# A change to a kernel

A Trainium2 kernel in raw Bass. Each change is traced through the code before it is run; then its result is given, and at the end why.

## The inputs

From the reference program:

~~~python
kernel_name = 'mk_conv_preact_d2_conv_nchw128_68fb1d'
~~~

The reference program's inputs, by name, type and shape:

~~~text
x: float32 [4, 128, 128, 128]
L0_conv_ln_w: float32 [128]
L0_conv_ln_b: float32 [128]
L0_conv_W_in: float32 [512, 128]
L0_conv_conv_w: float32 [256, 4]
L0_conv_conv_b: float32 [256]
L0_conv_W_xproj: float32 [40, 256]
L0_conv_W_dt: float32 [256, 8]
L0_conv_b_dt: float32 [256]
L0_conv_A_log: float32 [256, 16]
L0_conv_D: float32 [256]
L0_conv_W_out: float32 [128, 256]
L1_conv_weight: float32 [128, 1152]
L1_conv_offset_w: float32 [18, 128, 3, 3]
L1_conv_mask_w: float32 [9, 128, 3, 3]
~~~

## The kernel

This version passes the check below. Parts that the changes do not touch are left out, as marked.

~~~python
from contextlib import ExitStack
import numpy as np
import concourse.bass as bass
from concourse import mybir
F32 = mybir.dt.float32
I32 = mybir.dt.int32
U32 = mybir.dt.uint32
ALU = mybir.AluOpType
ACT = mybir.ActivationFunctionType
P = 128
NB, C, H, W = 4, 128, 128, 128
L = H * W
DI, NH = 256, 2
NS, R = 16, 8
KC = 4
XR = R + 2 * NS
T = 512
NJ = L // T
ROWS = T // W
GN = 4
NG = NS // GN
EPS = 1e-5
KK = 9
NO = 3 * KK
TW = W + 3
LO, HI = -2.0, 128.0
def wait(eng, sem, value):
    if not isinstance(value, int) or value > 0:
        eng.wait_ge(sem, value)
def build(nc, A, out):
    x_img = A["x"].rearrange("b c h w -> b c (h w)")
    out_img = out.rearrange("b c h w -> b c (h w)")
    x1_dram = nc.dram_tensor("x1_dram", (NB, C, L), F32).ap()
    bc_dram = nc.dram_tensor("bc_dram", (NB, 2, NS, T), F32).ap()
    g_dram = nc.dram_tensor("g_dram", (NB, C, (H + 2) * W), F32).ap()
    table = nc.dram_tensor("table", (NB * TW * TW, 4 * C), F32).ap()
    with ExitStack() as keep:
        def kept(name, shape, dt=F32):
            return keep.enter_context(nc.sbuf_tensor(name, shape, dt))
        K = {
            "ident": kept("ident", [P, P]),
            "group_mean": kept("group_mean", [P, P]),
            "eps": kept("eps", [P, 1]),
            "affine1": kept("affine1", [P, 2, NB]),
            "affine2": kept("affine2", [P, 2, NB]),
            "stats2": kept("stats2", [P, NB, NJ * 6]),
        }
        with ExitStack() as layer0:
            def held(name, shape, dt=F32):
                return layer0.enter_context(nc.sbuf_tensor(name, shape, dt))
            M = {
                "center": held("center", [P, P]),
                "center_b": held("center_b", [P, NB, P]),
                "shift_b": held("shift_b", [P, NB]),
                "mean_all": held("mean_all", [P, P]),
# ... lines 56 to 66 stand in the diff
            mamba_block(nc, x_img, x1_dram, bc_dram, K, M)
        gn2_block(nc, K, g_dram, table)
        table_block(nc, K, x1_dram, g_dram, table)
        deform_block(nc, A, K, x1_dram, g_dram, table, out_img)
class Names:
    def __init__(self, nc, ctx):
        self.nc, self.ctx = nc, ctx
    def sem(self, name):
        return self.ctx.enter_context(self.nc.semaphore(name))
    def sb(self, name, shape, dt=F32):
        return self.ctx.enter_context(self.nc.sbuf_tensor(name, shape, dt))
    def ps(self, name, shape):
        return self.ctx.enter_context(self.nc.psum_tensor(name, shape, F32))
def affine_pe(pe, K, mv, psum, mv_ready, spread_ready, mean_out, var_out):
    pe.wait_ge(mv_ready, 1)
    pe.matmul(psum[:, 0:NB], K["group_mean"][:, :], mv[:, :, 0], start=True, stop=True).then_inc(mean_out, 1)
    pe.wait_ge(spread_ready, 1)
    pe.matmul(psum[:, NB:2 * NB], K["group_mean"][:, :], mv[:, :, 1], start=True, stop=True).then_inc(var_out, 1)
def affine_dve(dve, link, mv, psum, tmp, affine, mv_ready, spread_ready, mean_out, root_ready):
    dve.wait_ge(mean_out, 1)
    link(dve.tensor_copy(tmp[:, 0, :], psum[:, 0:NB]))
    link(dve.tensor_tensor(tmp[:, 1, :], mv[:, :, 0], tmp[:, 0, :], ALU.subtract))
    link(dve.tensor_tensor(tmp[:, 1, :], tmp[:, 1, :], tmp[:, 1, :], ALU.mult))
    dve.tensor_tensor(mv[:, :, 1], mv[:, :, 1], tmp[:, 1, :], ALU.add).then_inc(spread_ready, 1)
    dve.wait_ge(root_ready, 1)
    link(dve.reciprocal(affine[:, 0, :], tmp[:, 2, :]))
    link(dve.tensor_tensor(tmp[:, 1, :], tmp[:, 0, :], affine[:, 0, :], ALU.mult))
    link(dve.tensor_scalar(affine[:, 1, :], tmp[:, 1, :], -1.0, None, ALU.mult))
def gn1_block(nc, A, x_img, K, M):
    XT = 4 * T
    with ExitStack() as ctx:
        n = Names(nc, ctx)
        xin = n.sb("gn1_x", [P, NB, XT])
        stats = n.sb("gn1_stats", [P, NB, NJ * 6])
        mv = n.sb("gn1_mv", [P, NB, 2])
        tmp = n.sb("gn1_tmp", [P, 3, NB])
        a_log = n.sb("a_log", [P, NH, NS])
# ... lines 104 to 110 stand in the diff
        loaded = [n.sem(f"gn1_loaded{b}") for b in range(NB)]
        weights = n.sem("weights_loaded")
        stats_done = n.sem("gn1_stats_done")
        mv_ready, spread_ready = n.sem("gn1_mv_ready"), n.sem("gn1_spread_ready")
        mean_out, var_out, root_ready = n.sem("gn1_mean_out"), n.sem("gn1_var_out"), n.sem("gn1_root")
        affine_ready, bias_out, shift_out = n.sem("gn1_affine"), n.sem("bias_out"), n.sem("shift_out")
        exp_ready, chain = n.sem("a_exp_ready"), n.sem("gn1_chain")
        block = ctx.enter_context(nc.Block())
        loads = [(K["ident"][:, :], A["ident"]), (K["group_mean"][:, :], A["group_mean"]),
                 (M["center"][:, :], A["center"]), (M["mean_all"][:, :], A["mean_all"]),
                 (w_raw[:, :], A["w_in"]), (M["w_x"][:, :, :], A["w_x"].rearrange("(h p) m -> p h m", p=P)),
                 (M["w_dt"][:, :], A["w_dt"]), (M["w_out"][:, :, :], A["w_out"].rearrange("(h p) m -> p h m", p=P)),
                 (M["vecs"][:, :, 0:1], A["conv_b"].rearrange("(h p o) -> p h o", p=P, o=1)),
                 (M["vecs"][:, :, 1:2], A["b_dt"].rearrange("(h p o) -> p h o", p=P, o=1)),
                 (a_log[:, :, :], A["a_log"].rearrange("(h p) m -> p h m", p=P)),
# ... lines 126 to 132 stand in the diff
            for b in range(NB):
                sp.dma_start(xin[:, b, :], x_img[b, :, 0:XT]).then_inc(loaded[b], 16)
            with sp.Fori(1, NL) as j:
                for b in range(NB):
                    sp.wait_ge(stats_done, j * NB + (b + 1 - NB))
                    sp.dma_start(xin[:, b, :], x_img[b, :, bass.ds(j * XT, XT)]).then_inc(loaded[b], 16)
        @block.scalar
        def _(act):
            with nc.allow_non_contiguous_dma(reason="vectors, once"):
                for dst, src in loads:
                    act.dma_start(dst, src).then_inc(weights, 16)
            act.wait_ge(weights, 16 * len(loads))
            nc.scalar.activation(M["a_neg"][:, :, :], a_log[:, :, :], ACT.Exp).then_inc(exp_ready, 1)
            act.wait_ge(var_out, 1)
            nc.scalar.activation(tmp[:, 2, :], psum[:, NB:2 * NB], ACT.Sqrt, bias=K["eps"][:, :]).then_inc(root_ready, 1)
        @block.tensor
        def _(pe):
            pe.wait_ge(weights, 16 * len(loads))
            affine_pe(pe, K, mv, psum, mv_ready, spread_ready, mean_out, var_out)
            for m in range(4):
                last = pe.matmul(bias_psum[:, m:m + 1], w_raw[:, m * P:(m + 1) * P], ln_wb[:, 1:2],
                                 start=True, stop=True)
            last.then_inc(bias_out, 1)
            pe.wait_ge(affine_ready, 1)
            pe.matmul(shift_psum[:, 0:NB], M["center"][:, :], K["affine1"][:, 1, :], start=True, stop=True)\
                .then_inc(shift_out, 1)
        @block.vector
        def _(dve):
            count = [0]
            def link(ins):
                count[0] += 1
                ins.then_inc(chain, 1)
                dve.wait_ge(chain, count[0])
            link(dve.memset(K["eps"][:, :], EPS))
            def chunk(j):
                for b in range(NB):
                    dve.wait_ge(loaded[b], j * 16 + 16)
                    for q in range(XT // T):
                        at = (j * (XT // T) + q) * 6
                        where = slice(at, at + 6) if isinstance(at, int) else bass.ds(at, 6)
                        last = dve.bn_stats(stats[:, b, where], xin[:, b, q * T:(q + 1) * T])
                    last.then_inc(stats_done, 1)
            for j in range(NL):
                chunk(j)
            dve.wait_ge(stats_done, NL * NB)
            for b in range(NB):
                last = dve.bn_aggr(mv[:, b, :], stats[:, b, :])
            link(last)
            dve.wait_ge(weights, 16 * len(loads))
            dve.sem_inc(mv_ready, 1)
            affine_dve(dve, link, mv, psum, tmp, K["affine1"], mv_ready, spread_ready, mean_out, root_ready)
            dve.sem_inc(affine_ready, 1)
            for b in range(NB):
                dve.tensor_scalar(M["center_b"][:, b, :], M["center"][:, :], K["affine1"][:, 0, b:b + 1], None, ALU.mult)
            dve.tensor_scalar(M["w_in"][:, :], w_raw[:, :], ln_wb[:, 0:1], None, ALU.mult)
# ... lines 188 to 194 stand in the diff
            dve.tensor_copy(M["bias_in"][:, :], bias_psum[:, 0:4])
            dve.wait_ge(shift_out, 1)
            link(dve.tensor_copy(M["shift_b"][:, :], shift_psum[:, 0:NB]))
def mamba_block(nc, x_img, x1_dram, bc_dram, K, M):
    RA, RD, RH, RP = 2, 2, 4, 4
    FS = 11
    with ExitStack() as ctx:
# ... lines 202 to 213 stand in the diff
        soft = n.sb("soft_tail", [P, NH, T])
        relu = n.sb("soft_relu", [P, NH, T])
        Bb = n.sb("B_rows", [P, NS, T])
        Cb = n.sb("C_rows", [P, NS, T])
        dbu = n.sb("dBu", [P, RD, NH, T])
        hs = n.sb("states", [P, RH, NH, T])
        pr = n.sb("states_C", [P, RP, NH, T])
        carry = n.sb("carry", [P, NB, NS, NH])
        yg = n.sb("y_gated", [P, NH, T])
        dA = n.ps("dA", [P, RA, NH, T])
        y = n.ps("y", [P, NH, T])
        front = n.ps("front", [P, 2, T])
        x_loaded = [n.sem(f"x_loaded{b}") for b in range(NB)]
        x1_stored = [n.sem(f"x1_stored{b}") for b in range(NB)]
        bc_stored = n.sem("bc_stored")
        b_landed = [n.sem(f"b_landed{g}") for g in range(NG)]
        c_landed = [n.sem(f"c_landed{g}") for g in range(NG)]
        init_done = n.sem("init_done")
        pe_front = n.sem("pe_front")
        act_front = n.sem("act_front")
        rstd_ready = n.sem("rstd_ready")
        xn_ready = n.sem("xn_ready")
        soft_ready = n.sem("soft_ready")
        delta_ready = n.sem("delta_ready")
        du_ready = n.sem("du_ready")
        dA_ready = n.sem("dA_ready")
        dbu_made = n.sem("dbu_made")
        scanned = n.sem("scanned")
# ... lines 242 to 247 stand in the diff
        x1_counted = n.sem("x1_counted")
        soft_steps = n.sem("soft_steps")
        sp_pause = n.sem("sp_pause")
        dve_pause = n.sem("dve_pause")
        block = ctx.enter_context(nc.Block())
        def px(j):
            return slice(j * T, (j + 1) * T) if isinstance(j, int) else bass.ds(j * T, T)
        def later(j, b, k):
            return (j + (b + k) // NB, (b + k) % NB) if (b + k) // NB else (j, b + k)
        def schedule(eng, prologue, iteration):
            prologue()
            with eng.Fori(0, NJ - 1) as j:
                iteration(j, False)
            iteration(NJ - 1, True)
        @block.sync
        def _(sp):
            def load_x(j, b):
                sp.dma_start(xt[:, b, :], x_img[b, :, px(j)]).then_inc(x_loaded[b], 16)
            def move_bc(j, b):
                U = j * NB + b
                sp.wait_ge(act_front, U * FS + 10)
                sp.dma_start(bc_dram[b].rearrange("s n t -> (s n) t"), xdbl[R:XR, :]).then_inc(bc_stored, 16)
                sp.wait_ge(bc_stored, U * 16 + 16)
                sp.sem_inc(sp_pause, 1)
                for g in range(NG):
                    for s, dst, sem, made in ((0, Bb, b_landed, dbu_made), (1, Cb, c_landed, p_made)):
                        sp.wait_ge(made, U * NS + GN * (g + 1))
                        rows = bc_dram[b, s, g * GN:(g + 1) * GN, :]
                        sp.dma_start(dst[:, g * GN:(g + 1) * GN, :],
                                     rows.unsqueeze(0).to_broadcast([P, GN, T])).then_inc(sem[g], 16)
            def after_tail(j, b, last):
                U = j * NB + b
                sp.wait_ge(x1_added, U + 3)
                sp.dma_start(x1_dram[b, :, px(j)], xt[:, b, :]).then_inc(x1_stored[b], 16)
                if not last:
                    sp.wait_ge(x1_counted, U + 1)
                    sp.wait_ge(x1_stored[b], j * 16 + 16)
                    load_x(j + 1, b)
            def prologue():
                for b in range(NB):
                    load_x(0, b)
                move_bc(0, 0)
            def iteration(j, last):
                for b in range(NB):
                    if b > 0:
                        after_tail(j, b - 1, last)
                    if not (last and b == NB - 1):
                        move_bc(*later(j, b, 1))
                after_tail(j, NB - 1, last)
                if last:
                    for b in range(NB):
                        sp.wait_ge(x1_stored[b], 16 * NJ)
            schedule(sp, prologue, iteration)
        @block.scalar
        def _(act):
            def part_a(j, b, stage):
                V = j * NB + b
                if stage == 0:
                    act.wait_ge(pe_front, V * FS + 1)
                    nc.scalar.activation(sq[:, :], front[:, 0, :], ACT.Square, bias=M["shift_b"][:, b:b + 1])\
# ... lines 308 to 346 stand in the diff
                    nc.scalar.activation(soft[:, :, :], soft[:, :, :], ACT.Ln, bias=1.0).then_inc(soft_ready, 1)
            def keep(j, b, m):
                idx = (j * NB + b) * NS + m
                act.wait_ge(scanned, idx + 3)
                nc.scalar.activation(carry[:, b, m, :], hs[:, m % RH, :, T - 1], ACT.Copy).then_inc(h_kept, 1)
            def step(j, b, m):
                idx = (j * NB + b) * NS + m
                if m == 0:
                    act.wait_ge(delta_ready, j * NB + b + 1)
                act.wait_ge(scanned, idx + 1)
                for h in range(NH):
                    last = nc.scalar.activation(dA[:, m % RA, h, :], delta[:, b % 2, h, :], ACT.Exp,
                                                scale=M["a_neg"][:, h, m:m + 1])
                last.then_inc(dA_ready, 1)
            def prologue():
# ... lines 362 to 374 stand in the diff
                        if m >= 2:
                            keep(j, b, m - 2)
# ... lines 377 to 386 stand in the diff
        @block.gpsimd
        def _(pool):
            def step(j, b, m):
                U = j * NB + b
                if m == 0:
                    pool.wait_ge(du_ready, U + 1)
                if m % GN == 0:
                    pool.wait_ge(b_landed[m // GN], U * 16 + 16)
# ... lines 395 to 406 stand in the diff
            def stage(j, b, k):
                V, s = j * NB + b, b % 2
                if k == 0:
                    pe.wait_ge(x_loaded[b], j * 16 + 16)
                    pe.wait_ge(act_front, V * FS + 1)
                    last = pe.matmul(front[:, 0, :], M["center_b"][:, b, :], xt[:, b, :], start=True, stop=True)
                elif k == 1:
                    pe.wait_ge(act_front, V * FS + 2)
                    last = pe.matmul(front[:, 1, :], M["mean_all"][:, :], sq[:, :], start=True, stop=True)
                elif k in (2, 3, 4, 5):
                    if k == 2:
# ... lines 418 to 430 stand in the diff
                elif k == 8:
                    pe.wait_ge(act_front, V * FS + 9)
                    for h in range(NH):
                        last = pe.matmul(front[0:XR, 0, :], M["w_x"][:, h, :], u[:, s, h, :],
                                         start=h == 0, stop=h == NH - 1)
                else:
                    h = k - 9
                    pe.wait_ge(act_front, V * FS + 10)
                    last = pe.matmul(front[:, k % 2, :], M["w_dt"][:, h * P:(h + 1) * P], xdbl[0:R, :],
                                     start=True, stop=True)
                last.then_inc(pe_front, 1)
            def tail(j, b, bank_free):
                U = j * NB + b
                pe.wait_ge(gated, U + 2)
                pe.wait_ge(*bank_free)
# ... lines 446 to 486 stand in the diff
            def norm(j, b):
                V = j * NB + b
                dve.wait_ge(rstd_ready, V + 1)
                dve.scalar_tensor_tensor(out=xn[:, :], in0=front[:, 0, :], scalar=M["shift_b"][:, b:b + 1],
                                         in1=rstd[:, :], op0=ALU.add, op1=ALU.mult).then_inc(xn_ready, 1)
            def deltas(j, b):
# ... lines 493 to 500 stand in the diff
                dve.wait_ge(dbu_made, idx + NS + 1)
                dve.wait_ge(h_kept, idx + 1)
                for h in range(NH):
                    last = dve.tensor_tensor_scan(hs[:, m % RH, h, :], dA[:, m % RA, h, :], dbu[:, m % RD, h, :],
                                                  carry[:, b, m, h:h + 1], ALU.mult, ALU.add)
                last.then_inc(scanned, 1)
            def times_c(j, b, m):
                U = j * NB + b
                if m % GN == 0:
                    dve.wait_ge(c_landed[m // GN], U * 16 + 16)
                dve.wait_ge(scanned, U * NS + m + 3)
                dve.wait_ge(p_used, U * NS + m + 1)
                dve.tensor_tensor(pr[:, m % RP, :, :], hs[:, m % RH, :, :], Cb[:, m:m + 1, :].to_broadcast([P, NH, T]),
                                  ALU.mult).then_inc(p_made, 1)
# ... lines 515 to 521 stand in the diff
                dve.tensor_tensor(xt[:, b, :], xt[:, b, :], front[:, 1, :], ALU.add).then_inc(x1_added, 1)
                dve.wait_ge(x1_added, U + 3)
                dve.sem_inc(dve_pause, 1)
                where = slice(j * 6, j * 6 + 6) if isinstance(j, int) else bass.ds(j * 6, 6)
                dve.bn_stats(K["stats2"][:, b, where], xt[:, b, :]).then_inc(x1_counted, 1)
            def prologue():
                dve.sem_inc(scanned, 2)
                dve.sem_inc(p_made, NS)
                dve.sem_inc(p_used, RP)
                dve.sem_inc(gated, 1)
                dve.sem_inc(x1_added, 2)
                dve.memset(carry[:, :, :, :], 0.0).then_inc(init_done, 1)
                dve.memset(xin[:, :, :, 0:KC - 1], 0.0).then_inc(init_done, 1)
                dve.wait_ge(init_done, 2)
                norm(0, 0)
                deltas(0, 0)
                norm(0, 1)
            def iteration(j, last):
                for b in range(NB):
                    for m in range(NS):
# ... lines 542 to 554 stand in the diff
                add_x(j, NB - 1)
            schedule(dve, prologue, iteration)
def gn2_block(nc, K, g_dram, table):
    FZ = 2 * TW * 4 * C // P
    with ExitStack() as ctx:
        n = Names(nc, ctx)
        mv = n.sb("gn2_mv", [P, NB, 2])
        tmp = n.sb("gn2_tmp", [P, 3, NB])
        zeros = n.sb("zeros", [P, FZ])
        psum = n.ps("gn2_psum", [P, T])
        zero_ready, zeroed = n.sem("zero_ready"), n.sem("zeroed")
        mv_ready, spread_ready = n.sem("gn2_mv_ready"), n.sem("gn2_spread_ready")
        mean_out, var_out, root_ready = n.sem("gn2_mean_out"), n.sem("gn2_var_out"), n.sem("gn2_root")
        chain = n.sem("gn2_chain")
        block = ctx.enter_context(nc.Block())
        rows = table.rearrange("(b y x) c -> b y (x c)", b=NB, y=TW)
        @block.sync
        def _(sp):
            sp.wait_ge(zero_ready, 1)
            count = 0
            for b in range(NB):
                for y in (0, TW - 2):
                    flat = rows[b, y:y + 2, :].rearrange("y (q f) -> (y q) f", q=P // 2)
                    sp.dma_start(flat, zeros[:, :]).then_inc(zeroed, 16)
                    count += 16
                for y in (0, H + 1):
                    sp.dma_start(g_dram[b, :, y * W:(y + 1) * W], zeros[:, 0:W]).then_inc(zeroed, 16)
                    count += 16
            sp.wait_ge(zeroed, count)
            for b in range(NB):
                for x in (0, TW - 2):
                    sp.dma_start(rows[b, 1:P + 1, x * 4 * C:(x + 2) * 4 * C], zeros[:, 0:8 * C]).then_inc(zeroed, 16)
                    count += 16
            sp.wait_ge(zeroed, count)
        @block.scalar
        def _(act):
            act.wait_ge(var_out, 1)
            nc.scalar.activation(tmp[:, 2, :], psum[:, NB:2 * NB], ACT.Sqrt, bias=K["eps"][:, :]).then_inc(root_ready, 1)
        @block.tensor
        def _(pe):
            affine_pe(pe, K, mv, psum, mv_ready, spread_ready, mean_out, var_out)
        @block.vector
        def _(dve):
            count = [0]
            def link(ins):
                count[0] += 1
                ins.then_inc(chain, 1)
                dve.wait_ge(chain, count[0])
            dve.memset(zeros[:, :], 0.0).then_inc(zero_ready, 1)
            for b in range(NB):
                last = dve.bn_aggr(mv[:, b, :], K["stats2"][:, b, :])
            last.then_inc(mv_ready, 1)
            affine_dve(dve, link, mv, psum, tmp, K["affine2"], mv_ready, spread_ready, mean_out, root_ready)
def table_block(nc, K, x1_dram, g_dram, table):
    with ExitStack() as ctx:
        n = Names(nc, ctx)
        xa = n.sb("x1_in", [P, 2, T])
        ga = n.sb("g_chan", [P, 2, T])
        gt = n.sb("g_pix", [P, 2, ROWS, C])
        tp = n.ps("g_turned", [P, 2, ROWS, C])
        loaded = [n.sem(f"x1_loaded{s}") for s in range(2)]
        g_stored = [n.sem(f"g_stored{s}") for s in range(2)]
        t_stored = [n.sem(f"t_stored{s}") for s in range(2)]
        g_ready, turned, copied = n.sem("g_ready"), n.sem("turned"), n.sem("copied")
        block = ctx.enter_context(nc.Block())
        spots = table.rearrange("(b y x) c -> b x y c", b=NB, y=TW)
        def schedule(eng, iteration):
            iteration(0)
            with eng.Fori(1, NJ) as j:
                iteration(j)
        def span(start, size):
            return slice(start, start + size) if isinstance(start, int) else bass.ds(start, size)
        @block.sync
        def _(sp):
            def iteration(j):
                for b in range(NB):
                    V, s = j * NB + b, b % 2
                    wait(sp, g_ready, V - 1)
                    sp.dma_start(xa[:, s, :], x1_dram[b, :, span(j * T, T)]).then_inc(loaded[s], 16)
                    sp.wait_ge(g_ready, V + 1)
# ... lines 635 to 639 left out
        def _(act):
            def iteration(j):
                for b in range(NB):
# ... lines 643 to 647 left out
                    nc.scalar.activation(ga[:, s, :], xa[:, s, :], ACT.Identity, bias=K["affine2"][:, 1, b:b + 1],
                                         scale=K["affine2"][:, 0, b:b + 1]).then_inc(g_ready, 1)
            schedule(act, iteration)
        @block.tensor
        def _(pe):
            def iteration(j):
                for b in range(NB):
# ... lines 655 to 657 left out
                    for r in range(ROWS):
                        last = pe.transpose(tp[:, s, r, :], ga[:, s, r * W:(r + 1) * W], K["ident"][:, :])
# ... lines 660 to 685 left out
def deform_block(nc, A, K, x1_dram, g_dram, table, out_img):
    RG, RS, RV, RT = 4, 2, 2, 2
    with ExitStack() as ctx:
# ... lines 689 to 727 left out
        def later(j, b, k):
            return (j + (b + k) // NB, (b + k) % NB) if (b + k) // NB else (j, b + k)
# ... lines 730 to 739 left out
        def _(sp):
# ... lines 741 to 752 left out
            def prologue():
                sp.dma_start(w_off[:, :, :], A["w_off"]).then_inc(weights, 16)
                sp.dma_start(w_tap[:, :, :], A["w_tap"]).then_inc(weights, 16)
                sp.dma_start(base[:, :, :], A["base"]).then_inc(weights, 16)
# ... lines 757 to 760 left out
            def iteration(j, first, last):
                for b in range(NB):
                    if not (first and b == 0):
                        store(*before(j, b))
                        if not (last and b == NB - 1):
                            load_x(*later(j, b, 1))
                    if not (last and b >= NB - 2):
                        sp.wait_ge(off_out, j * NB + b + 1)
                        sp.sem_inc(sp_pause, 1)
                        load_slab(*later(j, b, 2))
# ... lines 771 to 791 left out
        def _(act):
# ... lines 793 to 800 left out
            def iteration(j, first, last):
                for b in range(NB):
                    for k in range(KK):
# ... lines 804 to 808 left out
                        if k == 3 and not (last and b == NB - 1):
                            masks(*later(j, b, 1))
            schedule(act, prologue, iteration, lambda: None)
        @block.tensor
        def _(pe):
# ... lines 814 to 822 left out
            def turn(j, b, k):
# ... lines 824 to 826 left out
                for r in range(ROWS):
                    for q in range(2):
                        last = pe.matmul(vp[:, (b * KK + k) % RV, r * W:(r + 1) * W],
                                         S[:, (b * KK + k) % RS, r, q * C:(q + 1) * C], K["ident"][:, :],
# ... lines 831 to 843 left out
            def iteration(j, first, last):
                for b in range(NB):
                    for k in range(KK):
# ... lines 847 to 849 left out
                        if k == 1 and not (last and b == NB - 1):
                            offsets(*later(j, b, 1))
# ... lines 852 to 854 left out
        def _(dve):
            def positions(j, b):
# ... lines 857 to 864 left out
                link(dve.tensor_tensor(pos[:, :, :], raw, base[:, :, :], ALU.add))
# ... lines 866 to 871 left out
                link(dve.scalar_tensor_tensor(out=flat[:, :, :], in0=cell[:, :, 0:KK], scalar=float(TW),
                                              in1=cell[:, :, KK:2 * KK], op0=ALU.mult, op1=ALU.add))
                link(dve.tensor_scalar(index[:, s, :, :].rearrange("p k r -> p r k"), flat[:, :, :],
                                       float(b * TW * TW + 2 * TW + 2), None, ALU.add))
                link(dve.tensor_scalar(rest[:, :, :], frac[:, :, :], -1.0, 1.0, ALU.mult, ALU.add))
                link(dve.tensor_tensor(wy[:, 0, :, :], rest[:, :, 0:KK], mask[:, :, :], ALU.mult))
                link(dve.tensor_tensor(wy[:, 1, :, :], frac[:, :, 0:KK], mask[:, :, :], ALU.mult))
                dve.sem_inc(pos_ready, 1)
                for q in range(4):
                    side = (rest, frac)[q % 2][:, :, KK:2 * KK]
                    last = dve.tensor_tensor(wts[:, s, :, :, q].rearrange("p k r -> p r k"), wy[:, q // 2, :, :], side,
                                             ALU.mult)
                link(last)
                if b == NB - 1:
                    link(dve.tensor_scalar(base[:, :, 0:KK], base[:, :, 0:KK], float(ROWS), None, ALU.add))
# ... lines 887 to 890 left out
            def weigh(j, b, k):
# ... lines 892 to 896 left out
                dve.tensor_tensor(g, g, w, ALU.mult).then_inc(weighted, 1)
            def pair(j, b, k):
# ... lines 899 to 902 left out
                dve.tensor_tensor(S[:, (b * KK + k) % RS, :, :], g[:, :, 0:2 * C], g[:, :, 2 * C:4 * C], ALU.add)\
                    .then_inc(added, 1)
            def finish(j, b):
# ... lines 906 to 908 left out
                dve.tensor_tensor(xr[:, s, :], xr[:, s, :], acc[:, s, :], ALU.add).then_inc(finished, 1)
# ... lines 910 to 915 left out
            def iteration(j, first, last):
                for b in range(NB):
                    for k in range(KK):
# ... lines 919 to 923 left out
                        if k == 4 and not (last and b == NB - 1):
                            positions(*later(j, b, 1))
# ... lines 926 to 929 left out
def kernel(**inputs):
# ... lines 931 to 942 left out
    arrays = {
        "x": f["x"],
        "ident": eye,
# ... lines 946 to 952 left out
        "a_log": f["L0_conv_A_log"], "skip": f["L0_conv_D"], "w_out": f["L0_conv_W_out"].T,
# ... lines 954 to 962 left out
~~~

## The check

Each version is built for the chip and then run in the instruction-level simulator with its race detector on. The run must end, and the outputs must be finite and agree with the reference within bounds. A version can fail by a data race, a semaphore race, a deadlock, NaN or inf, wrong values, a read of memory that it has not written, or a refusal by the build. The simulator fills memory that was never written with NaN and refuses most reads of bytes that still belong to an earlier tile. The race detector takes semaphore waits and drains, with what follows from them, as order. Queue order serves between TensorE's matmuls and transposes, except in the row-tile case below; on another engine it does not order a compute instruction's write after an earlier compute instruction's read, whatever the distance. It also counts as data races, when nothing orders them, two engines on one PSUM bank and 32-partition quadrant, reads included; two matmuls from different row tiles of one tiling mode into one bank and quadrant; and two Pool instructions in which different Q7 cores both read or both write the same 16 partitions, the cores being counted from each operand's start partition. A wait on an engine's compute instruction covers its earlier compute instructions. Most reads of SBUF or PSUM bytes last written under another tensor's name are refused, padding included.

## Change 1, to the kernel above

~~~diff
--- before.py
+++ after.py
@@ -56,11 +56,10 @@
                 "w_in": held("w_in", [P, 2 * DI]),
                 "bias_in": held("bias_in", [P, 4]),
                 "conv_diag": held("conv_diag", [P, NH, KC, P]),
-                "skip_diag": held("skip_diag", [P, NH, P]),
                 "w_x": held("w_x", [P, NH, XR]),
                 "w_dt": held("w_dt", [R, DI]),
                 "w_out": held("w_out", [P, NH, C]),
-                "vecs": held("vecs", [P, NH, 2]),
+                "vecs": held("vecs", [P, NH, 3]),
                 "a_neg": held("a_neg", [P, NH, NS]),
             }
             gn1_block(nc, A, x_img, K, M)
@@ -104,7 +103,6 @@
         ln_wb = n.sb("ln_wb", [P, 2])
         w_raw = n.sb("w_raw", [P, 2 * DI])
         taps = n.sb("conv_taps", [P, NH, KC])
-        skip = n.sb("skip", [P, NH])
         psum = n.ps("gn1_psum", [P, T])
         bias_psum = n.ps("bias_psum", [P, T])
         shift_psum = n.ps("shift_psum", [P, T])
@@ -126,7 +124,7 @@
                  (ln_wb[:, 0:1], A["ln_w"].rearrange("(p o) -> p o", o=1)),
                  (ln_wb[:, 1:2], A["ln_b"].rearrange("(p o) -> p o", o=1)),
                  (taps[:, :, :], A["conv_w"].rearrange("(h p) k -> p h k", p=P)),
-                 (skip[:, :], A["skip"].rearrange("(h p) -> p h", p=P))]
+                 (M["vecs"][:, :, 2:3], A["skip"].rearrange("(h p o) -> p h o", p=P, o=1))]
         NL = L // XT
         @block.sync
         def _(sp):
@@ -188,7 +186,6 @@
             for h in range(NH):
                 for k in range(KC):
                     dve.tensor_scalar(M["conv_diag"][:, h, k, :], K["ident"][:, :], taps[:, h, k:k + 1], None, ALU.mult)
-                dve.tensor_scalar(M["skip_diag"][:, h, :], K["ident"][:, :], skip[:, h:h + 1], None, ALU.mult)
             dve.wait_ge(exp_ready, 1)
             dve.tensor_scalar(M["a_neg"][:, :, :], M["a_neg"][:, :, :], -1.0, None, ALU.mult)
             dve.wait_ge(bias_out, 1)
@@ -202,12 +199,11 @@
         n = Names(nc, ctx)
         xt = n.sb("x_tile", [P, NB, T])
         sq = n.sb("squares", [P, T])
-        lnv = n.sb("ln_var", [P, T])
         rstd = n.sb("rstd", [P, T])
         xn = n.sb("x_norm", [P, T])
         xin = n.sb("x_inner", [P, NB, NH, KC - 1 + T])
         u = n.sb("u", [P, 2, NH, T])
-        sz = n.sb("gate", [P, 2, NH, T])
+        sz = n.sb("gate", [P, NB, NH, T])
         delta = n.sb("delta", [P, 2, NH, T])
         du = n.sb("delta_u", [P, 2, NH, T])
         xdbl = n.sb("x_dbl", [XR, T])
@@ -242,6 +238,7 @@
         h_kept = n.sem("h_kept")
         p_made = n.sem("p_made")
         p_used = n.sem("p_used")
+        skipped = n.sem("skipped")
         gated = n.sem("gated")
         wo_out = n.sem("wo_out")
         x1_added = n.sem("x1_added")
@@ -308,39 +305,41 @@
                         .then_inc(act_front, 1)
                 elif stage == 1:
                     act.wait_ge(pe_front, V * FS + 2)
-                    nc.scalar.activation(lnv[:, :], front[:, 1, :], ACT.Ln, bias=K["eps"][:, :]).then_inc(act_front, 1)
+                    nc.scalar.activation(rstd[:, :], front[:, 1, :], ACT.Ln, bias=K["eps"][:, :]).then_inc(act_front, 1)
                     act.wait_ge(act_front, V * FS + 3)
-                    nc.scalar.activation(rstd[:, :], lnv[:, :], ACT.Exp, scale=-0.5).then_inc(rstd_ready, 1)
+                    nc.scalar.activation(rstd[:, :], rstd[:, :], ACT.Exp, scale=-0.5).then_inc(rstd_ready, 1)
+                elif stage in (2, 3):
+                    h = stage - 2
+                    act.wait_ge(pe_front, V * FS + 3 + h)
+                    nc.scalar.activation(xin[:, b, h, KC - 1:], front[:, h, :], ACT.Identity,
+                                         bias=M["bias_in"][:, h:h + 1]).then_inc(act_front, 1)
                 else:
-                    for h in range(NH):
-                        act.wait_ge(pe_front, V * FS + 3 + h)
-                        nc.scalar.activation(xin[:, b, h, KC - 1:], front[:, h, :], ACT.Identity,
-                                             bias=M["bias_in"][:, h:h + 1]).then_inc(act_front, 1)
+                    h = stage - 4
+                    act.wait_ge(pe_front, V * FS + 5 + h)
+                    nc.scalar.activation(sz[:, b, h, :], front[:, h, :], ACT.Identity,
+                                         bias=M["bias_in"][:, 2 + h:3 + h]).then_inc(act_front, 1)
             def part_b(j, b, stage):
                 V, s = j * NB + b, b % 2
                 if stage == 0:
-                    for h in range(NH):
-                        act.wait_ge(pe_front, V * FS + 5 + h)
-                        nc.scalar.activation(sz[:, s, h, :], front[:, h, :], ACT.Identity,
-                                             bias=M["bias_in"][:, 2 + h:3 + h]).then_inc(act_front, 1)
-                elif stage == 1:
                     act.wait_ge(act_front, V * FS + 7)
-                    nc.scalar.activation(sz[:, s, :, :], sz[:, s, :, :], ACT.Silu)
+                    nc.scalar.activation(sz[:, b, :, :], sz[:, b, :, :], ACT.Silu)
                     for h in range(NH):
                         act.wait_ge(pe_front, V * FS + 7 + h)
                         nc.scalar.activation(u[:, s, h, :], front[:, h, :], ACT.Silu,
                                              bias=M["vecs"][:, h, 0:1]).then_inc(act_front, 1)
+                    nc.scalar.preload_act_table_set("natural_log_exp_and_others")
                     nc.scalar.activation(xin[:, b, :, 0:KC - 1], xin[:, b, :, T:], ACT.Copy)
-                elif stage == 2:
+                elif stage == 1:
                     act.wait_ge(pe_front, V * FS + 9)
                     nc.scalar.activation(xdbl[:, :], front[0:XR, 0, :], ACT.Copy).then_inc(act_front, 1)
+                elif stage in (2, 3):
+                    h = stage - 2
+                    act.wait_ge(pe_front, V * FS + 10 + h)
+                    nc.scalar.activation(soft[:, h, :], front[:, 1 - h, :], ACT.Abs, bias=M["vecs"][:, h, 1:2])\
+                        .then_inc(soft_steps, 1)
+                    nc.scalar.activation(relu[:, h, :], front[:, 1 - h, :], ACT.Relu, bias=M["vecs"][:, h, 1:2])\
+                        .then_inc(act_front, 1)
                 else:
-                    for h in range(NH):
-                        act.wait_ge(pe_front, V * FS + 10 + h)
-                        nc.scalar.activation(soft[:, h, :], front[:, 1 - h, :], ACT.Abs, bias=M["vecs"][:, h, 1:2])\
-                            .then_inc(soft_steps, 1)
-                        nc.scalar.activation(relu[:, h, :], front[:, 1 - h, :], ACT.Relu, bias=M["vecs"][:, h, 1:2])\
-                            .then_inc(act_front, 1)
                     act.wait_ge(soft_steps, V * 3 + 2)
                     nc.scalar.activation(soft[:, :, :], soft[:, :, :], ACT.Exp, scale=-1.0).then_inc(soft_steps, 1)
                     act.wait_ge(soft_steps, V * 3 + 3)
@@ -362,13 +361,16 @@
                 act.sem_inc(act_front, 1)
                 act.sem_inc(h_kept, RH)
                 act.wait_ge(init_done, 2)
-                for stage in range(3):
+                nc.scalar.preload_act_table_set("natural_log_exp_and_others")
+                for stage in range(6):
                     part_a(0, 0, stage)
-                for stage in range(4):
+                for stage in range(5):
                     part_b(0, 0, stage)
-                for stage in range(3):
+                for stage in range(2):
                     part_a(0, 1, stage)
-            B_AT, A_AT = {5: 0, 8: 1, 9: 2, 11: 3}, {12: 0, 13: 1, 15: 2}
+            B_AT = {7: (0,), 10: (1,), 11: (2,), 12: (3, 4)}
+            A_AT = {13: (0,), 15: (1,)}
+            LATE_AT = {0: (2, 3), 1: (4,), 2: (5,)}
             def iteration(j, last):
                 for b in range(NB):
                     for m in range(NS):
@@ -377,10 +379,14 @@
                         elif b > 0:
                             keep(j, b - 1, NS - 2 + m)
                         step(j, b, m)
-                        if m in B_AT and not (last and b == NB - 1):
-                            part_b(*later(j, b, 1), B_AT[m])
-                        if m in A_AT and not (last and b >= NB - 2):
-                            part_a(*later(j, b, 2), A_AT[m])
+                        if not (last and b == NB - 1):
+                            for stage in LATE_AT.get(m, ()):
+                                part_a(*later(j, b, 1), stage)
+                            for stage in B_AT.get(m, ()):
+                                part_b(*later(j, b, 1), stage)
+                        if not (last and b >= NB - 2):
+                            for stage in A_AT.get(m, ()):
+                                part_a(*later(j, b, 2), stage)
                 for m in range(NS - 2, NS):
                     keep(j, NB - 1, m)
             schedule(act, prologue, iteration)
@@ -395,12 +401,19 @@
                 pool.wait_ge(scanned, U * NS + m + 1)
                 nc.gpsimd.tensor_tensor(dbu[:, m % RD, :, :], du[:, b % 2, :, :],
                                         Bb[:, m:m + 1, :].to_broadcast([P, NH, T]), ALU.mult).then_inc(dbu_made, 1)
+            def delta_u(j, b):
+                pool.wait_ge(delta_ready, j * NB + b + 1)
+                nc.gpsimd.tensor_tensor(du[:, b % 2, :, :], delta[:, b % 2, :, :], u[:, b % 2, :, :], ALU.mult)\
+                    .then_inc(du_ready, 1)
             def prologue():
                 pool.sem_inc(dbu_made, NS)
+                delta_u(0, 0)
             def iteration(j, last):
                 for b in range(NB):
                     for m in range(NS):
                         step(j, b, m)
+                    if not (last and b == NB - 1):
+                        delta_u(*later(j, b, 1))
             schedule(pool, prologue, iteration)
         @block.tensor
         def _(pe):
@@ -418,13 +431,13 @@
                         pe.wait_ge(xn_ready, V + 1)
                     elif k >= 4:
                         pe.wait_ge(act_front, V * FS + k)
-                    if k == 5:
-                        pe.wait_ge(x1_added, V + 1)
                     last = pe.matmul(front[:, k % 2, :], M["w_in"][:, (k - 2) * P:(k - 1) * P], xn[:, :],
                                      start=True, stop=True)
                 elif k in (6, 7):
                     h = k - 6
                     pe.wait_ge(act_front, V * FS + k)
+                    if k == 7:
+                        pe.wait_ge(x1_added, V + 1)
                     for t in range(KC):
                         last = pe.matmul(front[:, k % 2, :], M["conv_diag"][:, h, t, :], xin[:, b, h, t:t + T],
                                          start=t == 0, stop=t == KC - 1)
@@ -446,41 +459,39 @@
                 for h in range(NH):
                     last = pe.matmul(front[:, 1, :], M["w_out"][:, h, :], yg[:, h, :], start=h == 0, stop=h == NH - 1)
                 last.then_inc(wo_out, 1)
-            def begin(j, b):
-                pe.wait_ge(gated, j * NB + b + 1)
-                for h in range(NH):
-                    pe.matmul(y[:, h, :], M["skip_diag"][:, h, :], u[:, b % 2, h, :], start=True, stop=False)
             def step(j, b, m):
                 idx = (j * NB + b) * NS + m
                 pe.wait_ge(p_made, idx + NS + 1)
+                if m == 0:
+                    pe.wait_ge(gated, j * NB + b + 1)
                 for h in range(NH):
-                    last = pe.matmul(y[:, h, :], K["ident"][:, :], pr[:, m % RP, h, :], start=False, stop=m == NS - 1)
+                    last = pe.matmul(y[:, h, :], K["ident"][:, :], pr[:, m % RP, h, :], start=m == 0, stop=m == NS - 1)
                 last.then_inc(p_used, 1)
             def prologue():
                 pe.wait_ge(init_done, 2)
                 for k in range(FS):
                     stage(0, 0, k)
-                for k in range(4):
+                for k in range(6):
                     stage(0, 1, k)
-            B_AT = {1: (4, 5), 2: (6,), 3: (7,), 6: (8,), 7: (9, 10)}
-            A_AT = {8: (0,), 10: (1,), 13: (2, 3)}
+            B_AT = {2: (7,), 6: (8,), 8: (9, 10)}
+            A_AT = {9: (0,), 11: (1,), 13: (2,), 14: (3,), 15: (4, 5)}
             def iteration(j, last):
                 for b in range(NB):
                     U = j * NB + b
+                    if not (last and b == NB - 1):
+                        stage(*later(j, b, 1), 6)
                     if b > 0:
-                        done = (U + 1) * FS if last and b == NB - 1 else (U + 1) * FS + 5
-                        tail(j, b - 1, (act_front, done))
-                    begin(j, b)
+                        tail(j, b - 1, (act_front, (U + 1) * FS + (0 if last and b == NB - 1 else 7)))
                     for m in range(NS):
                         step(j, b, m)
-                        if m in B_AT and not (last and b == NB - 1):
-                            for k in B_AT[m]:
+                        if not (last and b == NB - 1):
+                            for k in B_AT.get(m, ()):
                                 stage(*later(j, b, 1), k)
-                        if m in A_AT and not (last and b >= NB - 2):
-                            for k in A_AT[m]:
+                        if not (last and b >= NB - 2):
+                            for k in A_AT.get(m, ()):
                                 stage(*later(j, b, 2), k)
                 U = j * NB + NB - 1
-                tail(j, NB - 1, (x1_added, U + 2) if last else (act_front, (U + 2) * FS + 5))
+                tail(j, NB - 1, (x1_added, U + 2) if last else (act_front, (U + 2) * FS + 7))
             schedule(pe, prologue, iteration)
         @block.vector
         def _(dve):
@@ -493,8 +504,6 @@
                 V, s = j * NB + b, b % 2
                 dve.wait_ge(soft_ready, V + 1)
                 dve.tensor_tensor(delta[:, s, :, :], relu[:, :, :], soft[:, :, :], ALU.add).then_inc(delta_ready, 1)
-                dve.wait_ge(delta_ready, V + 1)
-                dve.tensor_tensor(du[:, s, :, :], delta[:, s, :, :], u[:, s, :, :], ALU.mult).then_inc(du_ready, 1)
             def scan(j, b, m):
                 idx = (j * NB + b) * NS + m
                 dve.wait_ge(dA_ready, idx + 1)
@@ -515,7 +524,12 @@
             def gate(j, b):
                 U = j * NB + b
                 dve.wait_ge(p_used, (U + 1) * NS + RP)
-                dve.tensor_tensor(yg[:, :, :], y[:, :, :], sz[:, b % 2, :, :], ALU.mult).then_inc(gated, 1)
+                for h in range(NH):
+                    last = dve.scalar_tensor_tensor(out=yg[:, h, :], in0=u[:, b % 2, h, :], scalar=M["vecs"][:, h, 2:3],
+                                                    in1=y[:, h, :], op0=ALU.mult, op1=ALU.add)
+                last.then_inc(skipped, 1)
+                dve.wait_ge(skipped, U + 1)
+                dve.tensor_tensor(yg[:, :, :], yg[:, :, :], sz[:, b, :, :], ALU.mult).then_inc(gated, 1)
             def add_x(j, b):
                 U = j * NB + b
                 dve.wait_ge(wo_out, U + 1)
@@ -542,13 +556,13 @@
                         scan(j, b, m)
                         if m > 0:
                             times_c(j, b, m - 1)
-                        if m == 2 and b > 0:
+                        if m == 1 and b > 0:
                             gate(j, b - 1)
                         if m == 3 and b > 0:
                             add_x(j, b - 1)
-                        if m == 11 and not (last and b == NB - 1):
+                        if m == 13 and not (last and b == NB - 1):
                             deltas(*later(j, b, 1))
-                        if m == 13 and not (last and b >= NB - 2):
+                        if m == 14 and not (last and b >= NB - 2):
                             norm(*later(j, b, 2))
                     times_c(j, b, NS - 1)
                 gate(j, NB - 1)
~~~

### Trace

1. Hunks in order.
- M: `skip_diag` removed; `vecs` is [P,NH,3].
- gn1: `skip` tile removed; its DMA now fills `vecs[:, :, 2:3]`, semaphore `weights`.
- gn1 vector: the `skip_diag` build is removed.
- mamba tiles: `lnv` removed; `gate` goes from 2 to NB slots.
- New semaphore `skipped`.
- ACT: Ln/Exp work in place in `rstd`; `part_a` has stages 0-5, `part_b` 0-4; table preloads added.
- ACT schedule: `B_AT`, `A_AT` and new `LATE_AT`, which runs `part_a` stages 2-5 in the next unit.
- Pool: `delta_u` takes over `du`.
- PE: the `x1_added` wait moves from stage 5 to 7; `begin` removed; `step` starts at m == 0; prologue and tables change; the `tail` thresholds become +7.
- DVE: `deltas` loses `du`; `gate` adds the skip term; the positions of gate, deltas and norm shift.

2. Does SBUF still fit? K: 512+512+4+32+32+3072 = 4164. M: 512+2048+16+512+2048+16+4096+320+1024+1024+24+128 = 11768. Mamba: xt 8192, sq/rstd/xn 6144, xin 16480, u 8192, gate 16384, delta 8192, du 8192, xdbl 2048, soft/relu 8192, B/C 65536, dbu 8192, hs 16384, pr 16384, carry 512, yg 4096 = 193120. The sum is 209052 bytes. The Trainium skill puts the usable part at about 208 KiB, so about 3,700 bytes remain.

3. Is `vecs[:, h, 2:3]` written before it is read? Its load is in `loads`, and the gn1 vector code waits `weights, 16 * len(loads)`. The mamba block follows in a later block. In `gate`, `in0` and the scalar are SBUF and `in1=y` is the one PSUM tensor, which is legal.

4. `act_front` counts, with 1 from the prologue, per unit V: sq 1, Ln 2, stages 2,3 make 4, stages 4,5 make 6, the two u writes 8, xdbl 9, the two relu writes 11. FS = 11 agrees. Threshold V*11+7 therefore means `part_a` stage 5 of V is finished.

5. `rstd` in place: Exp waits `act_front, V * FS + 3`, which is Ln done. The earlier reader norm(V-1) posts `xn_ready`, on which PE stage 2 of V-1 waits before the `pe_front` value that this Ln awaits. Ordered.

6. `du` on Pool: for unit U+1 the write goes to the slot that Pool read in U-1. `pool.wait_ge(delta_ready, ...)` follows DVE's deltas at m = 13 of U, issued after scan waits on `dbu_made` of unit U. That covers Pool's steps of U-1. The u operand is covered through `soft_ready`, which ACT posts after u.

7. u slot reuse: ACT writes u for U+1 at m = 7 of U, after `scanned, idx + 1`, meaning scans through m = 5 are complete. DVE's `gate(j, b - 1)` at m = 1 is an earlier DVE instruction and is covered by that wait. `sz[:, b]` is reused only four units later.

8. `begin` took its wait on `gated, j * NB + b + 1` with it; `step` repeats it at m == 0 before `start=True`, so y cannot be overwritten while gate reads it.

9. PE at m = 15 of U-1 now runs stages 4,5 of V = U+1, awaiting V*11+4 and +5, the ACT stages 2,3 that `LATE_AT[0]` places at m = 0 of U. Does that stall? Those ACT stages need only PE stages 2,3 (m = 13, 14), `scanned` through earlier scans, and `delta_ready` from m = 13. They can run once DVE has finished U-1's scans, which it has because PE step 15 needed `times_c` 15.

10. Tail inside a trip, U = 1 (b = 1): `tail(j, 0, (act_front, 2*11+7 = 29))`. This needs ACT stage 5 of V = 2, at m = 2 of U = 1. `keep` and `step` there need scan m = 0 of U = 1. DVE performs scans 0 to 3 before `add_x` at m = 3, so the wait is met. `LATE_AT` and the in-trip threshold agree.

11. Tail at the end of a trip, j = 0: U = 3, not last, `tail(j, NB - 1, ... (act_front, (U + 2) * FS + 7))` = 62. Who posts the 62nd? After V = 4 the total is 1+55 = 56. V = 5 adds sq 57 and Ln 58 at m = 13 and 15 of U = 3, then stages 2,3 (59, 60) at m = 0 of unit 4, stage 4 (61) at m = 1, stage 5 (62) at m = 2 of unit 4.

12. What does ACT need to reach m = 2 of unit 4 (j = 1, b = 0)? First comes `keep(j, b, m - 2)` with idx = 64: `act.wait_ge(scanned, idx + 3)` = 67. DVE starts `scanned` at 2, so 67 needs 65 scans, the last being scan(1, 0, 0). `step` at m = 2 likewise waits for 67.

13. When does DVE issue scan(1, 0, 0)? It is in the next trip. Trip 0 closes with `gate(j, NB - 1)` and `add_x(j, NB - 1)`. `add_x` begins with `dve.wait_ge(wo_out, U + 1)` = 4. The fourth `wo_out` comes only from the PE tail of step 11, which is at its `pe.wait_ge(*bank_free)`.

14. Can anything break the ring? `wo_out` has no increment in the printed lines other than tail's. The printed increments of `scanned` are the prologue's 2 and one per scan. No other stage can supply the 62nd `act_front`, since ACT issues in program order and its next four increments are those of step 11. The removed threshold +5 needed 60, which the old schedule posted at m = 15 of unit 3; the new one moved past the trip boundary. The ring is DVE on `wo_out`, PE on `act_front` 62, ACT on `scanned` 67, DVE.

15. Does a race come earlier? Bank 1: stage 7's `x1_added, V + 1` follows the tail and means adds through V-2, the last tail, before the bank is rewritten. Bank 0: stage 6 waits +6, stage 4 done. The `xin` Copy precedes the xdbl increment, so later `act_front` waits cover it. `yg` is rewritten only after `add_x` of the prior unit consumed `wo_out`. In the final trip, the b = 3 threshold (U+1)*11 means relu h = 0 has left bank 1. None is open. The signature of the preload call is not printed, and nothing rests on it.

16. The ring is closed on every schedule at the end of the first trip: three engines wait on one another, with no value able to arrive from elsewhere. The forecast is that this version hangs there, with no earlier fault seen in memory, space or operands.

Verdict before the run: it deadlocks (chance of passing: 3 in 100).

### Result

The version deadlocked.

~~~text
DeadlockException: Deadlock detected!
simulate(): machine quiescent with 18 timeline(s) still parked — deadlock:
  Core 0: DVE waits for PE, PE waits for ACT, ACT waits for DVE.
  The program has branches, so an instruction said to be still to come may never run.
  Core 0: DVE is stuck at I-4194 (TensorTensor, kernel.py:536): wo_out (Sem149) is 3 and must be >= 4. PE I-2574 (Matmult, kernel.py:460) adds 1 on each pass of its loop, and PE is stuck in that loop at I-2993; 7 more instructions would add to it.
  Core 0: PE is stuck at I-2993 (Matmult, kernel.py:460): act_front (Sem135) is 61 and must be >= 62. ACT I-736 (Activation, kernel.py:314) adds 1 o
~~~

## Trying a fix

Steps 11 to 14 found this ring. DVE holds `wo_out` at 3 of 4, and PE's closing tail holds `act_front` at 61 of 62. The ACT line is cut. The missing increments belong to unit 5, deferred past the trip boundary by `LATE_AT`.

~~~diff
--- before.py
+++ after.py
@@ -367,5 +367,5 @@
                 for stage in range(5):
                     part_b(0, 0, stage)
-                for stage in range(2):
+                for stage in range(6):
                     part_a(0, 1, stage)
             B_AT = {7: (0,), 10: (1,), 11: (2,), 12: (3, 4)}
@@ -381,5 +381,5 @@
                         step(j, b, m)
                         if not (last and b == NB - 1):
-                            for stage in LATE_AT.get(m, ()):
+                            for stage in LATE_AT.get(m, ()) if b > 0 else ():
                                 part_a(*later(j, b, 1), stage)
                             for stage in B_AT.get(m, ()):
@@ -390,4 +390,7 @@
                 for m in range(NS - 2, NS):
                     keep(j, NB - 1, m)
+                if not last:
+                    for stage in range(2, 6):
+                        part_a(*later(j, NB - 1, 2), stage)
             schedule(act, prologue, iteration)
         @block.gpsimd
~~~

ACT now empties both banks for unit 5 before its trip ends, needing only PE stages 2 to 5, so `act_front` reaches 62 without a new scan. Unit 1 gets the same stages in the prologue, and b = 0 skips them, so each unit still posts 11. No space is added. The earlier `xin` and `gate` writes go to slots whose readers finished units before. A race hidden by the hang remains the main risk. Chance of passing: 86 in 100.

The patched version passed the check.

The pass confirms that the ring is gone and that no second fault lay behind it in this check; the patched version was not run on a chip. The patch cures the fault and adds no wait. It gives up the deferral of ACT stages 2 to 5 that were issued at b = 0, which are those of the b = 1 units. "The missing increments" is too many: at 61 of 62 only the one of stage 5 was missing, and stages 2 to 4 of unit 5 had posted theirs. "needing only PE stages 2 to 5" is false: the closing `keep` calls come first and need scans 14 and 15. No other printed place needs mending.

## Why change 1 failed

The deciding rule comes from the code: an increment awaited at the end of a trip must not lie behind work that the waiting engines issue only in the next trip. Before the change, PE issued stage 5 after the closing tail, which awaited only work that ACT had placed inside the same trip. A chip would hang too: the Trainium skill's page on hangs lists unsatisfiable semaphore waits as a cause.

The trace in hindsight. The forecast of the trace was right. Steps 11 to 14 decided it, and their counts recompute. The message confirms step 10, since the three tails inside trip 0 got through, and also settles step 9, as PE passed its stages 4 and 5. The patched version keeps the rest of the change, which settles that the tiles of step 2 fit and the race doubts of steps 5 to 8 and 15 for the simulator only. Its ACT stages 2 to 5 run earlier for b = 1, so for that slot the run speaks of the patched order. Step 15 rested nothing on the unprinted preload signature.

To carry over. When a software-pipelined schedule moves a stage past a loop's trip boundary, recount each wait at the end of the trip: its increment must come before the posting engine needs anything that the waiting engines issue only in the next trip.
